# A change to a kernel

A Trainium2 kernel in raw Bass. Each change is traced through the code before it is run; then its result is given, and at the end why.

## The inputs

From the reference program:

~~~python
kernel_name = 'mk_flamingo_gated_d2_seqx_r8_1b48c5'
~~~

The reference program's inputs, by name, type and shape:

~~~text
x: float32 [8, 128, 128]
ctx_1024: float32 [8, 77, 128]
g_xattn: float32 [2]
g_ffn: float32 [2]
L0_xattn_wq: float32 [128, 128]
L0_xattn_wk: float32 [64, 128]
L0_xattn_wv: float32 [64, 128]
L0_xattn_wo: float32 [128, 128]
L0_xattn_ln_gamma: float32 [128]
L0_xattn_ln_beta: float32 [128]
L0_ffn_router_w: float32 [128, 8]
L0_ffn_w1: float32 [8, 128, 256]
L0_ffn_w2: float32 [8, 256, 128]
L1_xattn_Wq: float32 [128, 128]
L1_xattn_bq: float32 [128]
L1_xattn_Wk: float32 [128, 128]
L1_xattn_bk: float32 [128]
L1_xattn_Wv: float32 [128, 128]
L1_xattn_bv: float32 [128]
L1_xattn_Wo: float32 [128, 128]
L1_xattn_bo: float32 [128]
L1_ffn_gate_w1: float32 [128, 128]
L1_ffn_gate_b1: float32 [128]
L1_ffn_gate_w2: float32 [8, 128]
L1_ffn_gate_b2: float32 [8]
L1_ffn_W1: float32 [512, 128]
L1_ffn_b1: float32 [512]
L1_ffn_W2: float32 [128, 512]
L1_ffn_b2: float32 [128]
L1_ffn_TW1: float32 [8, 512, 128]
L1_ffn_Tb1: float32 [8, 512]
L1_ffn_TW2: float32 [8, 128, 512]
L1_ffn_Tb2: float32 [8, 128]
~~~

## The kernel

This version passes the check below. Parts that the changes do not touch are left out, as marked.

~~~python
from contextlib import ExitStack
import math
import concourse.bass as bass
from concourse import mybir
F32 = mybir.dt.float32
ACT = mybir.ActivationFunctionType
ALU = mybir.AluOpType
AX = mybir.AxisListType
B, TOK, D = 8, 128, 128
NK = 77
H, HD, KVH = 16, 8, 8
E0, F0 = 8, 256
E1, F1 = 8, 512
R = D // E1
NJ = D // R
CK0, CK1 = F0 // 128, F1 // 128
WAVES = 2
WB = B // WAVES
WT = WB * TOK
MB = 2
EXPERTS = WAVES * E0
AHEAD = 2
HG = 4
NGR = H // HG
HALVES, SIDES = 2, 2
NC, CH = 3, 103
KEYS = HG * NK
ROOM = NC * CH
VW = HG * HD + HG
STEPS = B * HALVES
AHEAD_A = 4
LAG = 2
PRING = 4
TURN_O = LAG + 2
LOOP = STEPS + TURN_O
MAGIC = 1.5 * 2.0 ** 23
ROWS = 3 * D + 4
C_ROWSEL = 128
C_RANK = C_ROWSEL + R
C_MASK4 = C_RANK + 8
C_KB0 = C_MASK4 + HG
C_MV32 = C_KB0 + 1
C_MV4 = C_MV32 + NC * HG * HD
C_KBM = C_MV4 + NC * HG
C_ALL = C_KBM + HG
W_Q, W_K, W_V, W_O, W_ALL = 0, 256, 512, 640, 768
NORMS = ["ctx0", ("q0", 0), ("q0", 1), ("mid0", 0), ("rms0", 0), ("moe", 0), ("mid0", 1), ("rms0", 1), ("moe", 1),
         ("q1", 0), ("q1", 1), ("ffn1", 0), ("ffn1", 1), ("ffn1", 2), ("ffn1", 3)]
NORM_FORM = {"ctx0": (1.0 / D, 1e-6), "q0": (1.0 + 1e-6, 1e-11), "mid0": (1.0, 1e-5), "rms0": (1.0 / D, 1e-6),
             "moe": (1.0, 1e-5), "q1": (1.0, 1e-5), "ffn1": (1.0, 1e-5)}
VALUES_AT = {4: (0, 1), 5: (2, 3), 8: (4, 5), 11: (6, 7)}
MASKS_AT = [3, 5, 8, 9]
Q0_TURN, Q0_MAKE = 1, 2
POST_STEP = 2 * (WB - 1) + TURN_O
FFN_STEP = 7
UPS = {5: 0, 6: 1}
def build(nc, io):
    ctx = ExitStack()
    with ctx:
        def sb(name, shape, dt=F32):
            return ctx.enter_context(nc.sbuf_tensor(name, shape, dt))
        sems = {}
        def sem(name):
            if name not in sems:
                sems[name] = ctx.enter_context(nc.semaphore(name))
            return sems[name]
        rings = {r: [ctx.enter_context(nc.psum_tensor(f"ps_{r}{i}", [128, 512], F32)) for i in range(2)]
                 for r in "to"}
        for r in "as":
            rings[r] = [ctx.enter_context(nc.psum_tensor(f"ps_{r}", [128, 2, 512], F32))]
        place = {}
        taken = {r: 0 for r in rings}
        fulls = {(r, i): 0 for r in rings for i in range(len(rings[r]))}
        def open_bank(pe, key, ring, signalled=True):
            n = len(rings[ring])
            i = taken[ring] % n
            place[key] = (ring, i, taken[ring] // n, fulls[ring, i])
            taken[ring] += 1
            fulls[ring, i] += signalled
            if place[key][2]:
                pe.wait_ge(bank_free(key), place[key][2])
            return bank(key)
        def bank(key):
            r, i, _, _ = place[key]
            return rings[r][i]
        def bank_full(key):
            r, i, _, _ = place[key]
            return sem(f"full_{r}{i}")
        def bank_free(key):
            r, i, _, _ = place[key]
            return sem(f"free_{r}{i}")
        def wait_full(eng, key):
            eng.wait_ge(bank_full(key), place[key][3] + 1)
        def wait_read(eng, key):
            eng.wait_ge(bank_free(key), place[key][2] + 1)
# ... lines 96 to 98 left out
        y4 = sb("y4", [128, B, ROOM])
# ... lines 100 to 110 left out
        w0q = sb("w0q", [128, W_ALL])
# ... lines 112 to 115 left out
        w1 = sb("w1", [128, W_ALL])
# ... lines 117 to 131 left out
        def early_room(p, n):
            room[0] += n
            return early[0:p, room[0] - n:room[0]]
        kblk = [early_room(128, HALVES * B * ROOM).rearrange("p (a b s) -> p a b s", a=HALVES, b=B),
                sb("kblk1", [128, HALVES, B, ROOM])]
        y = early_room(NK, B * D).rearrange("p (b d) -> p b d", b=B)
        kraw = early_room(128, WAVES * HALVES * KEYS)
        w0 = kraw[:, 0:W_ALL]
        kraw = kraw.rearrange("p (n s) -> p n s", n=WAVES * HALVES)
        vm = [sb(f"vm{i}", [CH, B, NC, NGR, VW]) for i in range(2)]
        q2 = sb("q2", [128, HALVES, B * TOK])
        mx = sb("mx", [128, 3, HALVES, 128])
        p32 = sb("p32", [128, PRING, SIDES, NC * TOK])
        hT = p32[:, :, :, :].rearrange("p n r f -> p (n r f)")[:, 0:2 * CK0 * WT].rearrange(
            "p (n c t) -> p n c t", n=2, c=CK0)
        oT = sb("oT", [128, 2, HALVES * TOK])
        rden = sb("rden", [128, NGR, HG])
        lin = sb("lin", [128, WAVES, WB, D])
        mid = sb("mid", [128, WAVES, WB, D])
        linT = sb("linT", [128, B * TOK])
        st = sb("st", [128, len(NORMS), WB, 6])
        mv = sb("mv", [128, len(NORMS), WB, 2])
        sq = sb("sq", [128, len(NORMS), 8])
        nin = sb("nin", [128, len(NORMS), 8])
        rstd = sb("rstd", [128, len(NORMS), 8])
        amax = sb("amax", [128, len(NORMS), 8])
        am1 = sb("am1", [128, 8])
        am2 = sb("am2", [128, 8])
        comb = sb("comb", [128, len(NORMS), 8])
        inv = sb("inv", [128, len(NORMS), 8])
        magic = sb("magic", [128, 1])
# ... lines 163 to 184 left out
        block = ctx.enter_context(nc.Block())
        def batches(w):
            return range(w * WB, (w + 1) * WB)
        def lin_of(b):
            return lin[:, b // WB, b % WB, :]
        def flat(v):
            return v.rearrange("t b d -> t (b d)")
        def tokens(b):
            return slice(b * TOK, (b + 1) * TOK)
        def side(r):
            return slice(64 * r, 64 * (r + 1))
        @block.tensor
        def _(pe):
            def turn(key, ring, tiles):
                p = open_bank(pe, key, ring)
                for dst, src, n in tiles(p):
                    ins = pe.transpose(dst, src, ident[0:n, 0:n])
                ins.then_inc(bank_full(key), 1)
            def product(key, ring, terms):
                p = open_bank(pe, key, ring)
                for out, lhsT, rhs in terms(p):
                    ins = pe.matmul(out, lhsT, rhs, start=True, stop=True)
                ins.then_inc(bank_full(key), 1)
            def turn_context(layer, i):
                src = y if layer else yq
                if layer == 0:
                    pe.wait_ge(sem("yq"), i + 1)
                turn((f"y{layer}T", i), "t",
                     lambda p: [(p[:, k * NK:(k + 1) * NK], src[:, i * WB + k, :], NK) for k in range(WB)])
            def keys(layer, a, i, ring):
                weights = w1 if layer else w0q
                wait_read(pe, (f"y{layer}T", i))
                col = W_K + 128 * a
                product((f"k{layer}", a, i), ring,
                        lambda p: [(p[:, 0:WB * NK].rearrange("p (b s) -> p b s", b=WB), weights[:, col:col + 128],
                                    y4[:, i * WB:(i + 1) * WB, 0:NK])])
            def context_values(layer, b, ring):
                weights = w1 if layer else w0q
                wait_read(pe, (f"y{layer}T", b // WB))
                product((f"v{layer}", b), ring,
                        lambda p: [(p[0:CH, c * 128:(c + 1) * 128], y4[:, b, c * CH:(c + 1) * CH],
                                    weights[:, W_V:W_O]) for c in range(NC)])
            def turn_wave(key, src):
                turn(key, "t", lambda p: [(p[:, k * TOK:(k + 1) * TOK], src[:, k, :], 128) for k in range(WB)])
            def turn_queries(layer, w):
                pe.wait_ge(sem(f"lin_q{layer}"), w + 1)
                turn_wave((f"q{layer}T", w), lin[:, w, :, :])
            def queries(layer, w):
                wait_read(pe, (f"q{layer}T", w))
                weights = w1 if layer else w0q
                for a in range(HALVES):
                    product((f"q{layer}", w, a), "t",
                            lambda p: [(p[:, :], weights[:, W_Q + 128 * a:W_Q + 128 * (a + 1)],
                                        linT[:, w * WT:(w + 1) * WT])])
            def wait_keys(layer, a, i):
                if layer:
                    pe.wait_ge(sem("k1_masked"), 2 * i + a + 1)
                else:
                    wait_read(pe, ("k0", a, i))
            def scores_for_max(layer, n):
                b, a = n // HALVES, n % HALVES
                wait_read(pe, (f"q{layer}", b // WB, a))
                wait_keys(layer, a, b // WB)
                product((f"A{layer}", b, a), "a",
                        lambda p: [(p[:, r, 0:KEYS], q2[side(r), a, tokens(b)], kblk[layer][side(r), a, b, 0:KEYS])
                                   for r in range(SIDES)])
            def turn_maxima(layer, b):
                for a in range(HALVES):
                    wait_read(pe, (f"A{layer}", b, a))
                turn((f"m{layer}", b), "t",
                     lambda p: [(p[:, a * 128:(a + 1) * 128], mx[:, b % 3, a, :], 128) for a in range(HALVES)])
            def scores(layer, n):
                b, a = n // HALVES, n % HALVES
                wait_read(pe, (f"m{layer}", b))
                product((f"S{layer}", n), "s",
                        lambda p: [(p[0:CH, r, c * TOK:(c + 1) * TOK],
                                    kblk[layer][side(r), a, b, c * CH:(c + 1) * CH], q2[side(r), a, tokens(b)])
                                   for c in range(NC) for r in range(SIDES)])
            def values(layer, n):
                b, a = n // HALVES, n % HALVES
                key = (f"O{layer}", b)
                if n == 0:
                    pe.wait_ge(sem("sums_column"), NC * (layer + 1))
                if a == 0:
                    open_bank(pe, key, "o", signalled=False)
                    wait_read(pe, (f"v{layer}", b))
                wait_read(pe, (f"S{layer}", n))
                o = bank(key)
                for c in range(NC):
                    for r in range(SIDES):
                        ins = pe.matmul(o[64 * r:64 * r + VW, a * TOK:(a + 1) * TOK],
                                        vm[layer][:, b, c, SIDES * a + r, :],
                                        p32[0:CH, n % PRING, r, c * TOK:(c + 1) * TOK],
                                        start=(c == 0), stop=(c == NC - 1), skip_group_check=True)
                ins.then_inc(sem("pv_done"), 1)
            def turn_outputs(layer, b):
                wait_read(pe, (f"O{layer}", b))
                turn((f"oT{layer}", b), "t",
                     lambda p: [(p[:, a * 128:(a + 1) * 128], oT[:, b % 2, tokens(a)], 128) for a in range(HALVES)])
# ... lines 284 to 296 left out
            def turn_post0(w):
                pe.wait_ge(sem("lin_post0"), w + 1)
                turn_wave(("post0T", w), lin[:, w, :, :])
            def post0(w):
                wait_read(pe, ("post0T", w))
                product(("post0", w), "t",
                        lambda p: [(p[:, k * TOK:(k + 1) * TOK], linT[:, tokens(b)], w0q[:, W_O:W_ALL])
                                   for k, b in enumerate(batches(w))])
            def turn_post1(m):
                for k in range(MB):
                    wait_read(pe, ("oT1", m * MB + k))
                turn(("post1T", m), "t",
                     lambda p: [(p[:, k * TOK:(k + 1) * TOK], attn[:, m * MB + k, :], 128) for k in range(MB)])
            def post1(m):
                wait_read(pe, ("post1T", m))
                product(("post1", m), "t",
                        lambda p: [(p[:, k * TOK:(k + 1) * TOK], linT[:, tokens(m * MB + k)], w1[:, W_O:W_ALL])
                                   for k in range(MB)])
            def turn_experts(w):
                pe.wait_ge(sem("lin_moe"), w + 1)
                turn_wave(("moeT", w), lin[:, w, :, :])
            def route(w):
                wait_read(pe, ("moeT", w))
                product(("router", w), "t",
                        lambda p: [(p[:, k * E0:(k + 1) * E0], linT[:, tokens(w * WB + k)], router[:, :])
                                   for k in range(WB)])
            def hidden(n):
                w, e = n // E0, n % E0
                if e == 0:
                    wait_read(pe, ("moeT", w))
                product(("h", n), "as"[n % 2],
                        lambda p: [(p[:, c, :], moe1[:, e, c * 128:(c + 1) * 128], linT[:, w * WT:(w + 1) * WT])
                                   for c in range(CK0)])
            def expert_out(n):
                wait_read(pe, ("h", n))
                p = open_bank(pe, ("y", n), "o")
                for k in range(WB):
                    for c in range(CK0):
                        ins = pe.matmul(p[:, k * D:(k + 1) * D], hT[:, n % 2, c, k * TOK:(k + 1) * TOK],
                                        moe2[:, n % E0, c, :], start=(c == 0), stop=(c == CK0 - 1))
                ins.then_inc(bank_full(("y", n)), 1)
            def turn_ffn(m):
                pe.wait_ge(sem("lin_ffn1"), m + 1)
                turn(("ffnT", m), "t",
                     lambda p: [(p[:, k * TOK:(k + 1) * TOK], lin_of(m * MB + k), 128) for k in range(MB)])
            def ffn_gate(m):
                wait_read(pe, ("ffnT", m))
                product(("gate", m), "t", lambda p: [(p[:, 0:MB * TOK], gate1[:, :],
                                                      linT[:, m * MB * TOK:(m + 1) * MB * TOK])])
            pe.wait_ge(sem("constants"), 1)
            pe.wait_ge(sem("wsum"), 1)
            product("wsum", "t", lambda p: [(p[:, 0:4], ones[:, :], wsum[:, :])])
            pe.wait_ge(sem("loaded_const"), 16)
            turn_context(0, 0)
            pe.wait_ge(sem("w0q"), 1)
            for a in range(HALVES):
                keys(0, a, 0, "o")
            turn_queries(0, 0)
            queries(0, 0)
            turn_context(0, 1)
            context_values(0, 0, "o")
            for n in range(HALVES):
                scores_for_max(0, n)
            context_values(0, 1, "o")
            turn_maxima(0, 0)
            for n in range(HALVES, AHEAD_A):
                scores_for_max(0, n)
            def beside_layer0(i):
                if i % 2 == 0 and 2 <= i // 2 + 2 < B:
                    context_values(0, i // 2 + 2, "t")
                if i == Q0_TURN:
                    turn_queries(0, 1)
                if i == Q0_MAKE:
                    queries(0, 1)
                if i < HALVES:
                    keys(0, i, 1, "o")
                if i == POST_STEP + 3:
                    turn_post0(0)
                if i == POST_STEP + 4:
                    post0(0)
                if i == POST_STEP + 6:
                    turn_experts(0)
            attention(0, beside_layer0)
            for name in ("router", "moe1", "moe2", "w1"):
                pe.wait_ge(sem("loaded_" + name), 16)
            route(0)
            for n in range(AHEAD):
                hidden(n)
            for n in range(EXPERTS):
# ... lines 386 to 388 left out
                if n == E0 + 5:
                    scores_for_max(1, 1)
                if n + AHEAD < EXPERTS:
                    hidden(n + AHEAD)
                if n == 0:
                    turn_context(1, 0)
                if n == 1:
                    for a in range(HALVES):
                        keys(1, a, 0, "t")
                if n == 2:
                    turn_post0(1)
                if n == 3:
                    post0(1)
                if n == 4:
                    turn_experts(1)
                if n == 5:
                    route(1)
                if n in VALUES_AT:
                    for b in VALUES_AT[n]:
                        context_values(1, b, "t")
                if n == E0 - 2:
                    turn_context(1, 1)
                if n == E0 - 1:
                    for a in range(HALVES):
                        keys(1, a, 1, "t")
                if n == E0 + 1:
                    turn_queries(1, 0)
                if n == E0 + 2:
                    queries(1, 0)
# ... lines 418 to 444 left out
            def mixed(i):
                for c in range(2):
                    wait_read(pe, ("mix", (i + 1) * NJ // 2 - 2 + c))
            def ffn_up(b):
                product(("u", b), "o",
                        lambda p: [(p[:, c * TOK:(c + 1) * TOK], mw[:, 0, b, c * 128:(c + 1) * 128],
                                    linT[:, tokens(b)]) for c in range(CK1)])
# ... lines 452 to 484 left out
        def _(sp):
            def load(name, dst, src):
                sp.dma_start(dst, src).then_inc(sem("loaded_" + name), 16)
            load("y", y[:, :, :], io["ctx"].rearrange("b s d -> s b d"))
            load("w0", w0[:, :], io["w0"])
            load("x", x[:, :, :], io["x"].rearrange("b t d -> t b d"))
            load("const", const[:, :], io["const"])
            load("rows", rows[:, :], io["rows"].partition_broadcast(128))
            load("w1", w1[:, :], io["w1"])
            load("bias1", bias1[:, :], io["bias1"])
            load("router", router[:, :], io["router"])
            load("moe1", moe1[:, :, :], io["moe1"])
            load("moe2", moe2[:, :, :, :], io["moe2"])
            load("gate1", gate1[:, :], io["gate1"])
            load("gatec", gatec[:, :], io["gatec"])
            load("gate2", gate2[:, :], io["gate2"])
            load("gaug_b", gaug_b[:, :], io["gaug_b"])
            load("tb", tb[:, :], io["tb"])
            load("base0", base[0][:, :], io["base0"])
            load("base1", base[1][:, :], io["base1"])
            load("tw0", tw[0][:, :, :], io["tw0"])
            load("tw1", tw[1][:, :, :], io["tw1"])
            for b in range(B):
                wait_read(sp, ("out", b))
                sp.dma_start(io["out"][b], x[:, b, :]).then_inc(sem("stored"), 16)
            sp.wait_ge(sem("stored"), 16 * B)
        @block.gpsimd
        def _(pool):
            count = [0]
            def link(ins):
                count[0] += 1
                ins.then_inc(sem("pool_chain"), 1)
                pool.wait_ge(sem("pool_chain"), count[0])
            given = {k: n + 1 for n, k in enumerate(k for k in NORMS if k[0] not in ("c", "rms0"))}
            def inverse_root(key):
                i = norm_no[key]
                kind = key if isinstance(key, str) else key[0]
                scale, eps = NORM_FORM[kind]
                n, p = (8, NK) if kind == "ctx0" else (MB if kind == "ffn1" else WB, 128)
                if kind in ("ctx0", "rms0"):
                    pool.wait_ge(sem("squares"), 1 if kind == "ctx0" else 2 + key[1])
                    src = sq[0:p, i, 0:n]
                else:
                    pool.wait_ge(sem("variance"), given[key])
                    src = mv[0:p, i, 0:n, 1]
                link(pool.tensor_scalar(nin[0:p, i, 0:n], src, scale, eps, ALU.mult, ALU.add))
                pool.tensor_tensor(rstd[0:p, i, 0:n], nin[0:p, i, 0:n], neghalf[0:p, 0:n],
                                   ALU.pow).then_inc(sem("rstd"), 1)
            def routed(w):
                pool.wait_ge(sem("gap"), w + 1)
                pool.tensor_tensor(ediff[:, w, :], euler[:, :], gap[:, w, :], ALU.pow).then_inc(sem("ediff"), 1)
            def add_bias(w):
                pool.wait_ge(sem("lin_q1"), w + 1)
                pool.wait_ge(sem("tgbo"), 1)
                xw = x[:, w * WB:(w + 1) * WB, :]
                pool.tensor_tensor(xw, xw, tgbo[:, :].unsqueeze(1).to_broadcast([128, WB, D]), ALU.add).then_inc(
                    sem("bias_added"), 1)
            pool.memset(magic[:, :], MAGIC)
            pool.memset(neghalf[:, :], -0.5)
            pool.memset(euler[:, :], math.e)
            pool.memset(ones[:, :], 1.0).then_inc(sem("constants"), 1)
            pool.wait_ge(sem("constants"), 1)
            inverse_root("ctx0")
            pool.wait_ge(sem("loaded_const"), 16)
            for v in vm:
                for c in range(NC):
                    pool.tensor_copy(v[:, :, c, :, HG * HD:VW],
                                     mv4[:, c, :].unsqueeze(1).unsqueeze(1).to_broadcast([CH, B, NGR, HG])).then_inc(
                                         sem("sums_column"), 1)
            inverse_root(("q0", 0))
            inverse_root(("q0", 1))
            inverse_root(("mid0", 0))
            inverse_root(("rms0", 0))
            inverse_root(("moe", 0))
            inverse_root(("mid0", 1))
            routed(0)
            for n in range(EXPERTS):
                if n == 0:
                    inverse_root(("rms0", 1))
                if n == 3:
                    inverse_root(("moe", 1))
# ... lines 566 to 573 left out
            for m in range(B // MB):
                inverse_root(("ffn1", m))
            wait_read(pool, "gaug")
            pool.tensor_copy(gtok[:, :, :], gaug[:, :].unsqueeze(2).to_broadcast([E1 + 1, B, TOK])).then_inc(
                sem("gtok"), 1)
        @block.scalar
        def _(act):
            def move(key, dst, src, scale=1.0, bias=0.0):
                wait_full(act, key)
                act.activation(dst, src, ACT.Identity, bias=bias, scale=scale).then_inc(bank_free(key), 1)
            def turned_context(layer, i):
                key = (f"y{layer}T", i)
                move(key, y4[:, i * WB:(i + 1) * WB, 0:KEYS].rearrange("p b (h s) -> p b h s", h=HG),
                     bank(key)[:, 0:WB * NK].rearrange("p (b s) -> p b s", b=WB).unsqueeze(2).to_broadcast(
                         [128, WB, HG, NK]))
            def mask_keys0(a, i):
                key = ("k0", a, i)
                wait_full(act, key)
                for h in range(HG):
                    ins = act.activation(
                        kblk[0][:, a, i * WB:(i + 1) * WB, h * NK:(h + 1) * NK],
                        bank(key)[:, 0:WB * NK].rearrange("p (b s) -> p b s", b=WB), ACT.Identity,
                        scale=mask4[:, h:h + 1], bias=kbm[:, h:h + 1])
                ins.then_inc(bank_free(key), 1)
            def keys1(a, i):
                key = ("k1", a, i)
                wait_full(act, key)
                act.activation(kraw[:, 2 * i + a, :], bank(key)[:, 0:KEYS], ACT.Identity,
                               bias=bias1[:, 2 + a:3 + a]).then_inc(bank_free(key), 1)
                wait_read(act, key)
            def mask_keys1(n, h):
                i, a = n // HALVES, n % HALVES
                ins = act.activation(
                    kblk[1][:, a, i * WB:(i + 1) * WB, h * NK:(h + 1) * NK],
                    kraw[:, n, :].rearrange("p (b s) -> p b s", b=WB), ACT.Copy, scale=mask4[:, h:h + 1])
                if h == HG - 1:
                    ins.then_inc(sem("k1_masked"), 1)
            def turned(key, w, bias=0.0):
                move((key, w), linT[:, w * WT:(w + 1) * WT], bank((key, w))[:, :], bias=bias)
            def queries(layer, w):
                for a in range(HALVES):
                    key = (f"q{layer}", w, a)
                    move(key, q2[:, a, w * WT:(w + 1) * WT], bank(key)[:, :],
                         scale=HD ** -0.5 if layer else 1.0, bias=bias_q[:, a:a + 1] if layer else 0.0)
            def squares(src, dst, key, n, p):
                i = norm_no[key]
                for k in range(n):
                    ins = act.activation(dst(k), src(k), ACT.Square, accum_out=sq[0:p, i, k:k + 1])
                ins.then_inc(sem("squares"), 1)
            def round_tiles(dst, src, key, tiles, p, scales):
                i = norm_no[key]
                act.wait_ge(sem("quant_scales"), scales)
                for k in tiles:
                    ins = act.activation(dst(k), src(k), ACT.Identity, scale=comb[0:p, i, k:k + 1],
                                         bias=magic[0:p, 0:1])
                ins.then_inc(sem("rounded"), 1)
            def attention(layer, beside):
                for i in range(LOOP):
# ... lines 632 to 639 left out
                    if LAG <= i < STEPS + LAG and (i - LAG) % 2:
# ... lines 641 to 644 left out
                        key = (f"O{layer}", b)
                        act.activation(oT[:, b % 2, :], bank(key)[:, 0:HALVES * TOK], ACT.Identity).then_inc(
                            bank_free(key), 1)
                    beside(i)
            def hidden(n):
                if n >= EXPERTS:
                    return
                if n >= AHEAD:
                    wait_full(act, ("y", n - AHEAD))
                wait_full(act, ("h", n))
                act.activation(hT[:, n % 2, :, :], bank(("h", n))[:, :, :], ACT.Silu).then_inc(bank_free(("h", n)), 1)
            def squares_post(w):
                act.wait_ge(sem("centred"), w + 1)
                squares(lambda k: mid[:, w, k, :], lambda k: lin[:, w, k, :], ("rms0", w), WB, 128)
            def turned_group(key, m, bias=0.0):
                move((key, m), linT[:, m * MB * TOK:(m + 1) * MB * TOK], bank((key, m))[:, 0:MB * TOK], bias=bias)
            def ffn_gate(m):
                key = ("gate", m)
                wait_full(act, key)
                for k in range(MB):
                    b = m * MB + k
                    ins = act.activation(relu_out[:, k * TOK:(k + 1) * TOK], bank(key)[:, k * TOK:(k + 1) * TOK],
                                         ACT.Relu, bias=gatec[:, 0:1], accum_out=hs[:, b:b + 1])
                ins.then_inc(bank_free(key), 1)
                wait_read(act, key)
# ... lines 670 to 683 left out
            def beside_layer0(i):
                if i == 1:
                    mask_keys0(1, 1)
                if i == Q0_TURN:
                    turned("q0T", 1)
                if i == Q0_MAKE:
                    queries(0, 1)
                if i == POST_STEP + 1:
                    squares_post(0)
                if i == POST_STEP + 3:
                    turned("post0T", 0)
                if i == POST_STEP + 6:
                    turned("moeT", 0)
# ... lines 697 to 700 left out
            for n in range(EXPERTS):
# ... lines 702 to 705 left out
                if n == 1:
                    act.wait_ge(sem("loaded_bias1"), 16)
                    act.activation(bias_q[:, :], bias1[:, 0:HALVES], ACT.Copy, scale=HD ** -0.5).then_inc(
                        sem("scaled_bq"), 1)
                    act.wait_ge(sem("scaled_bq"), 1)
                    for a in range(HALVES):
                        keys1(a, 0)
                if n == 2:
                    turned("post0T", 1)
                if n == 4:
                    turned("moeT", 1)
                if n == E0 - 2:
                    turned_context(1, 1)
                if n == E0 - 1:
                    for a in range(HALVES):
                        keys1(a, 1)
                if n in MASKS_AT:
                    for h in range(HG):
                        mask_keys1(MASKS_AT.index(n), h)
                if n == E0 + 1:
                    turned("q1T", 0)
                if n == E0 + 2:
                    queries(1, 0)
            act.wait_ge(sem("loaded_gatec"), 16)
            act.activation(spare[:, :], tg[:, 0:2], ACT.Exp)
            def beside_layer1(i):
# ... lines 732 to 759 left out
        def _(dve):
            count = [0]
            def link(ins):
                count[0] += 1
                ins.then_inc(sem("dve_chain"), 1)
                dve.wait_ge(sem("dve_chain"), count[0])
            given = [0]
            def statistics(key, src, n=WB):
                i = norm_no[key]
                for k in range(n):
                    ins = dve.bn_stats(st[:, i, k, :], src(k))
                link(ins)
                for k in range(n):
                    ins = dve.bn_aggr(mv[:, i, k, :], st[:, i, k, :])
                ins.then_inc(sem("variance"), 1)
                given[0] += 1
                dve.wait_ge(sem("variance"), given[0])
            scales = [0]
            def quant_scales(key, p, n):
                i = norm_no[key]
                dve.wait_ge(sem("rstd"), i + 1)
                link(dve.tensor_tensor(am1[0:p, 0:n], amax[0:p, i, 0:n], rstd[0:p, i, 0:n], ALU.mult))
                link(dve.tensor_scalar(am1[0:p, 0:n], am1[0:p, 0:n], 1e-5, None, ALU.max))
                link(dve.reciprocal(am2[0:p, 0:n], am1[0:p, 0:n]))
                link(dve.tensor_scalar(inv[0:p, i, 0:n], am1[0:p, 0:n], 1.0 / 127.0, None, ALU.mult))
                scales[0] += 1
                dve.scalar_tensor_tensor(out=comb[0:p, i, 0:n], in0=am2[0:p, 0:n], scalar=127.0,
                                         in1=rstd[0:p, i, 0:n], op0=ALU.mult, op1=ALU.mult).then_inc(
                                             sem("quant_scales"), 1)
                dve.wait_ge(sem("quant_scales"), scales[0])
            def dequantise(tile, key, tiles, p, done, rounds):
                i = norm_no[key]
                dve.wait_ge(sem("rounded"), rounds)
                for k in tiles:
                    ins = dve.tensor_scalar(tile(k), tile(k), -MAGIC, inv[0:p, i, k:k + 1], ALU.add, ALU.mult)
                ins.then_inc(sem(done), 1)
            def quantise(dst, src, key, done):
                i = norm_no[key]
                for k in range(WB):
                    ins = dve.tensor_scalar(dst(k), src(k), comb[:, i, k:k + 1], MAGIC, ALU.mult, ALU.add)
                link(ins)
                for k in range(WB):
                    ins = dve.tensor_scalar(dst(k), dst(k), -MAGIC, inv[:, i, k:k + 1], ALU.add, ALU.mult)
                ins.then_inc(sem(done), 1)
            def mask_keys0(a, i):
                key = ("k0", a, i)
                wait_full(dve, key)
                for h in range(HG):
                    ins = dve.tensor_scalar(
                        kblk[0][:, a, i * WB:(i + 1) * WB, h * NK:(h + 1) * NK],
                        bank(key)[:, 0:WB * NK].rearrange("p (b s) -> p b s", b=WB), kb0, mask4[:, h:h + 1],
                        ALU.add, ALU.mult)
                ins.then_inc(bank_free(key), 1)
            def mask_values(layer, b):
                key = (f"v{layer}", b)
                wait_full(dve, key)
                dve.tensor_tensor(
                    vm[layer][:, b, :, :, 0:HG * HD],
                    bank(key)[0:CH, 0:NC * 128].rearrange("p (c g e) -> p c g e", c=NC, g=NGR),
                    mv32.unsqueeze(2).to_broadcast([CH, NC, NGR, HG * HD]), ALU.mult).then_inc(bank_free(key), 1)
            def normalise(key, dst, src, n=WB):
                i = norm_no[key]
                dve.wait_ge(sem("rstd"), i + 1)
                for k in range(n):
                    ins = dve.tensor_scalar(dst(k), src(k), mv[:, i, k, 0:1], rstd[:, i, k:k + 1],
                                            ALU.subtract, ALU.mult)
                return ins
            def x_tile(w):
                return lambda k: x[:, w * WB + k, :]
            def lin_tile(w):
                return lambda k: lin[:, w, k, :]
            def maxima(layer, n):
                b, a = n // HALVES, n % HALVES
                key = (f"A{layer}", b, a)
                wait_full(dve, key)
                dve.tensor_reduce(
                    mx[:, b % 3, a, :].rearrange("t (r c) -> t r c", r=SIDES)[:, :, 32:32 + HG],
                    bank(key)[:, :, 0:KEYS].rearrange("t r (h s) -> t r h s", h=HG), AX.X, ALU.max,
                    negate=True).then_inc(bank_free(key), 1)
            def shift_queries(layer, b):
                key = (f"m{layer}", b)
                wait_full(dve, key)
                v = q2[:, :, tokens(b)]
                dve.tensor_tensor(v, bank(key)[:, 0:HALVES * TOK].rearrange("p (a t) -> p a t", a=HALVES), v,
                                  ALU.add).then_inc(bank_free(key), 1)
            def outputs(layer, b):
                key = (f"oT{layer}", b)
                wait_full(dve, key)
                v = bank(key)[:, 0:HALVES * TOK].rearrange("t (g c) -> t g c", g=NGR)
                link(dve.reciprocal(rden[:, :, :], v[:, :, HG * HD:VW]))
                dve.tensor_tensor(attn[:, b, :].rearrange("t (g h d) -> t g h d", g=NGR, h=HG),
                                  v[:, :, 0:HG * HD].rearrange("t g (h d) -> t g h d", h=HG),
                                  rden[:, :, :].unsqueeze(3).to_broadcast([128, NGR, HG, HD]), ALU.mult).then_inc(
                                      bank_free(key), 1)
                wait_read(dve, key)
            def attention(layer, beside):
                for i in range(LOOP):
                    if i + AHEAD_A < STEPS:
                        maxima(layer, i + AHEAD_A)
                    if i % 2 == 0 and i // 2 + 1 < B:
                        shift_queries(layer, i // 2 + 1)
                    if i >= TURN_O and (i - TURN_O) % 2 == 0:
                        outputs(layer, (i - TURN_O) // 2)
                    beside(i)
            def residual(key, first, n, gate):
                wait_full(dve, key)
                xs = flat(x[:, first:first + n, :])
                dve.scalar_tensor_tensor(out=xs, in0=bank(key)[:, 0:n * D], scalar=tg[:, gate:gate + 1], in1=xs,
                                         op0=ALU.mult, op1=ALU.add).then_inc(bank_free(key), 1)
                wait_read(dve, key)
# ... lines 870 to 882 left out
            def post_scaled(w):
                i = norm_no[("mid0", w)]
                dve.wait_ge(sem("rstd"), i + 1)
                for k in range(WB):
                    ins = dve.scalar_tensor_tensor(out=mid[:, w, k, :], in0=mid[:, w, k, :],
                                                   scalar=rstd[:, i, k:k + 1], in1=beta, op0=ALU.mult, op1=ALU.add)
                ins.then_inc(sem("centred"), 1)
                dve.wait_ge(sem("centred"), w + 1)
                i = norm_no[("rms0", w)]
                link(dve.tensor_reduce(amax[:, i, 0:WB], mid[:, w, :, :], AX.X, ALU.max, apply_absolute_value=True))
            def post_scales(w):
                quant_scales(("rms0", w), 128, WB)
            def post_quantised(w):
                quantise(lin_tile(w), lambda k: mid[:, w, k, :], ("rms0", w), "lin_post0")
            def wide_e(v):
                return v.unsqueeze(2).to_broadcast([128, WB, E0])
            def experts_statistics(w):
                residual(("post0", w), w * WB, WB, 0)
                statistics(("moe", w), x_tile(w))
            def experts_norm(w):
                normalise(("moe", w), lin_tile(w), x_tile(w)).then_inc(sem("lin_moe"), 1)
            def route(w):
                rk = ("router", w)
                wait_full(dve, rk)
                dve.tensor_copy(logit[:, :, :], bank(rk)[:, 0:WB * E0].rearrange("t (b e) -> t b e", b=WB)).then_inc(
                    bank_free(rk), 1)
                wait_read(dve, rk)
                rank_b = rank.unsqueeze(1).to_broadcast([128, WB, E0])
                for pick, (lg, oh) in enumerate(((logit, oh1), (lg2, oh2))):
                    m, r = mm[:, 2 * pick, :], mm[:, 2 * pick + 1, :]
                    link(dve.tensor_reduce(m, lg[:, :, :], AX.X, ALU.max))
                    link(dve.tensor_tensor(code[:, :, :], lg[:, :, :], wide_e(m), ALU.is_equal))
                    link(dve.tensor_tensor(code[:, :, :], code[:, :, :], rank_b, ALU.mult))
                    link(dve.tensor_reduce(r, code[:, :, :], AX.X, ALU.max))
                    link(dve.tensor_tensor(oh[:, :, :], code[:, :, :], wide_e(r), ALU.is_equal))
                    if pick == 0:
                        link(dve.scalar_tensor_tensor(out=lg2[:, :, :], in0=oh1[:, :, :], scalar=-3.0e38,
                                                      in1=logit[:, :, :], op0=ALU.mult, op1=ALU.add))
                dve.tensor_tensor(gap[:, w, :], mm[:, 2, :], mm[:, 0, :], ALU.subtract).then_inc(sem("gap"), 1)
            def route_weights(w):
                dve.wait_ge(sem("ediff"), w + 1)
                link(dve.tensor_scalar(mm[:, 4, :], ediff[:, w, :], 1.0, None, ALU.add))
                link(dve.reciprocal(mm[:, 5, :], mm[:, 4, :]))
                link(dve.tensor_scalar(mm[:, 5, :], mm[:, 5, :], tg[:, 2:3], None, ALU.mult))
                link(dve.tensor_tensor(mm[:, 6, :], mm[:, 5, :], ediff[:, w, :], ALU.mult))
                link(dve.tensor_tensor(oh1[:, :, :], oh1[:, :, :], wide_e(mm[:, 5, :]), ALU.mult))
                link(dve.tensor_tensor(oh2[:, :, :], oh2[:, :, :], wide_e(mm[:, 6, :]), ALU.mult))
                dve.tensor_tensor(cw[:, w, :, :], oh1[:, :, :], oh2[:, :, :], ALU.add).then_inc(
                    sem("expert_weights"), 1)
            def add_expert(n):
                w, e = n // E0, n % E0
                if e == 0:
                    dve.wait_ge(sem("expert_weights"), w + 1)
                wait_full(dve, ("y", n))
                for k, b in enumerate(batches(w)):
                    ins = dve.scalar_tensor_tensor(out=x[:, b, :], in0=bank(("y", n))[:, k * D:(k + 1) * D],
                                                   scalar=cw[:, w, k, e:e + 1], in1=x[:, b, :], op0=ALU.mult,
                                                   op1=ALU.add)
                ins.then_inc(bank_free(("y", n)), 1)
                wait_read(dve, ("y", n))
            def queries_start(w):
                statistics(("q1", w), x_tile(w))
            def queries_norm(w):
                normalise(("q1", w), lin_tile(w), x_tile(w)).then_inc(sem("lin_q1"), 1)
            def ffn_statistics(m):
                residual(("post1", m), m * MB, MB, 1)
                statistics(("ffn1", m), lambda k: x[:, m * MB + k, :], MB)
            def ffn_norm(m):
                normalise(("ffn1", m), lambda k: lin_of(m * MB + k), lambda k: x[:, m * MB + k, :], MB).then_inc(
                    sem("lin_ffn1"), 1)
# ... lines 953 to 967 left out
            wait_full(dve, "wsum")
            dve.tensor_scalar(wsc[:, :], bank("wsum")[:, 0:4], 1.0 / (D * D), 1e-5, ALU.mult, ALU.max).then_inc(
                bank_free("wsum"), 1)
            wait_read(dve, "wsum")
# ... lines 972 to 974 left out
            def centre(w):
                i = norm_no[("q0", w)]
                for k in range(WB):
                    ins = dve.tensor_scalar(mid[:, w, k, :], x_tile(w)(k), mv[:, i, k, 0:1], None, ALU.subtract)
                link(ins)
            def centre_scales(w):
                i = norm_no[("q0", w)]
                link(dve.tensor_reduce(amax[:, i, 0:WB], mid[:, w, :, :], AX.X, ALU.max, apply_absolute_value=True))
                quant_scales(("q0", w), 128, WB)
            centre(0)
            centre_scales(0)
            dequantise(lambda k: yq[:, k, :], "ctx0", range(WB), NK, "yq", 1)
            for i, (a, b) in enumerate(w0part):
                ins = dve.tensor_scalar(w0q[:, a:b], w0[:, a:b], winv[:, i:i + 1], MAGIC, ALU.mult, ALU.add)
            link(ins)
            link(dve.tensor_scalar(w0q[:, :], w0q[:, :], -MAGIC, -1.0, ALU.add, ALU.max))
            for i, (a, b) in enumerate(w0part):
                ins = dve.tensor_scalar(w0q[:, a:b], w0q[:, a:b], 1.0, wsc[:, i:i + 1], ALU.min, ALU.mult)
            ins.then_inc(sem("w0q"), 1)
            dequantise(lin_tile(0), ("q0", 0), range(WB), 128, "lin_q0", 3)
            dequantise(lambda k: yq[:, k, :], "ctx0", range(WB, B), NK, "yq", 2)
            wait_full(dve, ("q0T", 0))
            dve.tensor_copy(linT[:, 0:WT], bank(("q0T", 0))[:, :]).then_inc(bank_free(("q0T", 0)), 1)
            dve.wait_ge(sem("loaded_const"), 16)
            mask_keys0(0, 0)
            statistics(("q0", 1), x_tile(1))
            mask_values(0, 0)
            maxima(0, 0)
            centre(1)
            maxima(0, 1)
            mask_values(0, 1)
            shift_queries(0, 0)
            maxima(0, 2)
            centre_scales(1)
            maxima(0, 3)
            dve.wait_ge(sem("loaded_rows"), 16)
            dve.wait_ge(sem("tanh_gates"), 1)
            def beside_layer0(i):
                if i % 2 == 0 and 2 <= i // 2 + 2 < B:
                    mask_values(0, i // 2 + 2)
                if i == 0:
                    quantise(lin_tile(1), lambda k: mid[:, 1, k, :], ("q0", 1), "lin_q0")
                    mask_keys0(0, 1)
                if i == Q0_MAKE + 1:
                    dve.tensor_scalar(tgbo[:, :], bo, tg[:, 1:2], None, ALU.mult).then_inc(sem("tgbo"), 1)
                if i >= TURN_O and (i - TURN_O) % 2 == 0:
                    post_batch((i - TURN_O) // 2)
                if i == POST_STEP + 1:
                    post_scaled(0)
                if i == POST_STEP + 2:
                    post_scales(0)
                    post_quantised(0)
                if i == POST_STEP + 5:
                    experts_statistics(0)
                    experts_norm(0)
# ... lines 1030 to 1033 left out
            for n in range(EXPERTS):
                add_expert(n)
                if n == 0:
                    post_scales(1)
                    post_quantised(1)
                if n == 3:
                    experts_statistics(1)
                if n == 4:
                    experts_norm(1)
                if n == 5:
                    route(1)
                if n in VALUES_AT:
                    for b in VALUES_AT[n]:
                        mask_values(1, b)
                if n == 6:
                    route_weights(1)
                if n == E0 - 1:
                    queries_start(0)
                if n == E0:
                    queries_norm(0)
                if n == E0 + 3:
                    maxima(1, 0)
                if n == E0 + 5:
# ... lines 1057 to 1062 left out
            def beside_layer1(i):
                if i == 0:
                    queries_norm(1)
                for m in range(B // MB - 1):
                    step = FFN_STEP + 2 * MB * m
                    if i == step + 1:
                        if m == 0:
                            dve.wait_ge(sem("bias_added"), WAVES)
                        ffn_statistics(m)
                    if i == step + 2:
                        ffn_norm(m)
# ... lines 1074 to 1104 left out
def kernel(**inputs):
# ... lines 1106 to 1111 left out
    def halves(w):
        out = _np.zeros((w.shape[0], HALVES, SIDES, 64), _np.float32)
        out[:, :, :, 0:32] = w.reshape(w.shape[0], HALVES, SIDES, 32)
        return out.reshape(w.shape[0], HALVES * SIDES * 64)
    def per_head(w):
        return _np.repeat(w.reshape(KVH, HD, D), H // KVH, axis=0).reshape(H * HD, D)
    const = _np.zeros((128, C_ALL), _np.float32)
    const[:, :128] = _np.eye(128)
    const[:, C_ROWSEL:C_RANK] = _np.tile(_np.eye(R), (E1, 1))
# ... lines 1121 to 1160 left out
    io = {k: nc.dram_tensor("in_" + k, a.shape, _mybir.dt.from_np(a.dtype), kind="ExternalInput").ap()
          for k, a in arrays.items()}
    io["out"] = nc.dram_tensor("out", (B, TOK, D), F32, kind="ExternalOutput").ap()
# ... lines 1164 to 1167 left out
~~~

## The check

Each version is built for the chip and then run in the instruction-level simulator with its race detector on. The run must end, and the outputs must be finite and agree with the reference within bounds. A version can fail by a data race, a semaphore race, a deadlock, NaN or inf, wrong values, a read of memory that it has not written, or a refusal by the build. The simulator fills memory that was never written with NaN and refuses most reads of bytes that still belong to an earlier tile. The race detector takes semaphore waits and drains, with what follows from them, as order. Queue order serves between TensorE's matmuls and transposes, except in the row-tile case below; on another engine it does not order a compute instruction's write after an earlier compute instruction's read, whatever the distance. It also counts as data races, when nothing orders them, two engines on one PSUM bank and 32-partition quadrant, reads included; two matmuls from different row tiles of one tiling mode into one bank and quadrant; and two Pool instructions in which different Q7 cores both read or both write the same 16 partitions, the cores being counted from each operand's start partition. A wait on an engine's compute instruction covers its earlier compute instructions. Most reads of SBUF or PSUM bytes last written under another tensor's name are refused, padding included.

## Change 1, to the kernel above

~~~diff
--- before.py
+++ after.py
@@ -48,7 +48,9 @@
          ("q1", 0), ("q1", 1), ("ffn1", 0), ("ffn1", 1), ("ffn1", 2), ("ffn1", 3)]
 NORM_FORM = {"ctx0": (1.0 / D, 1e-6), "q0": (1.0 + 1e-6, 1e-11), "mid0": (1.0, 1e-5), "rms0": (1.0 / D, 1e-6),
              "moe": (1.0, 1e-5), "q1": (1.0, 1e-5), "ffn1": (1.0, 1e-5)}
-VALUES_AT = {4: (0, 1), 5: (2, 3), 8: (4, 5), 11: (6, 7)}
+VALUES_AT = [1, E0]
+RUNS = [(h, c, max(h * NK, c * CH), min((h + 1) * NK, (c + 1) * CH)) for h in range(HG) for c in range(NC)]
+RUNS = [run for run in RUNS if run[2] < run[3]]
 MASKS_AT = [3, 5, 8, 9]
 Q0_TURN, Q0_MAKE = 1, 2
 POST_STEP = 2 * (WB - 1) + TURN_O
@@ -138,7 +140,10 @@
         kraw = early_room(128, WAVES * HALVES * KEYS)
         w0 = kraw[:, 0:W_ALL]
         kraw = kraw.rearrange("p (n s) -> p n s", n=WAVES * HALVES)
-        vm = [sb(f"vm{i}", [CH, B, NC, NGR, VW]) for i in range(2)]
+        vm = [sb("vm0", [CH, B, NC, NGR, VW]),
+              sb("vm1", [CH, NC, B, NGR, VW])[:, :, :, :, :].rearrange("p c b g e -> p b c g e")]
+        vtok = vm[0][0:NK, :, :, :, :].rearrange("s b c g e -> s (b c g e)")[:, 0:B * D].rearrange(
+            "s (b g e) -> s b g e", b=B, g=NGR)
         q2 = sb("q2", [128, HALVES, B * TOK])
         mx = sb("mx", [128, 3, HALVES, 128])
         p32 = sb("p32", [128, PRING, SIDES, NC * TOK])
@@ -218,12 +223,16 @@
                 product((f"k{layer}", a, i), ring,
                         lambda p: [(p[:, 0:WB * NK].rearrange("p (b s) -> p b s", b=WB), weights[:, col:col + 128],
                                     y4[:, i * WB:(i + 1) * WB, 0:NK])])
-            def context_values(layer, b, ring):
-                weights = w1 if layer else w0q
-                wait_read(pe, (f"y{layer}T", b // WB))
-                product((f"v{layer}", b), ring,
+            def context_values(b, ring):
+                wait_read(pe, ("y0T", b // WB))
+                product(("v0", b), ring,
                         lambda p: [(p[0:CH, c * 128:(c + 1) * 128], y4[:, b, c * CH:(c + 1) * CH],
-                                    weights[:, W_V:W_O]) for c in range(NC)])
+                                    w0q[:, W_V:W_O]) for c in range(NC)])
+            def values_by_key(i):
+                wait_read(pe, ("y1T", i))
+                product(("v1", i), "t",
+                        lambda p: [(p[0:NK, k * D:(k + 1) * D], y4[:, b, 0:NK], w1[:, W_V:W_O])
+                                   for k, b in enumerate(batches(i))])
             def turn_wave(key, src):
                 turn(key, "t", lambda p: [(p[:, k * TOK:(k + 1) * TOK], src[:, k, :], 128) for k in range(WB)])
             def turn_queries(layer, w):
@@ -267,7 +276,10 @@
                     pe.wait_ge(sem("sums_column"), NC * (layer + 1))
                 if a == 0:
                     open_bank(pe, key, "o", signalled=False)
-                    wait_read(pe, (f"v{layer}", b))
+                    if layer:
+                        pe.wait_ge(sem(f"spread_values{b // WB}"), 16 * len(RUNS))
+                    else:
+                        wait_read(pe, ("v0", b))
                 wait_read(pe, (f"S{layer}", n))
                 o = bank(key)
                 for c in range(NC):
@@ -354,16 +366,16 @@
             turn_queries(0, 0)
             queries(0, 0)
             turn_context(0, 1)
-            context_values(0, 0, "o")
+            context_values(0, "o")
             for n in range(HALVES):
                 scores_for_max(0, n)
-            context_values(0, 1, "o")
+            context_values(1, "o")
             turn_maxima(0, 0)
             for n in range(HALVES, AHEAD_A):
                 scores_for_max(0, n)
             def beside_layer0(i):
                 if i % 2 == 0 and 2 <= i // 2 + 2 < B:
-                    context_values(0, i // 2 + 2, "t")
+                    context_values(i // 2 + 2, "t")
                 if i == Q0_TURN:
                     turn_queries(0, 1)
                 if i == Q0_MAKE:
@@ -395,6 +407,8 @@
                 if n == 1:
                     for a in range(HALVES):
                         keys(1, a, 0, "t")
+                if n in VALUES_AT:
+                    values_by_key(VALUES_AT.index(n))
                 if n == 2:
                     turn_post0(1)
                 if n == 3:
@@ -403,9 +417,6 @@
                     turn_experts(1)
                 if n == 5:
                     route(1)
-                if n in VALUES_AT:
-                    for b in VALUES_AT[n]:
-                        context_values(1, b, "t")
                 if n == E0 - 2:
                     turn_context(1, 1)
                 if n == E0 - 1:
@@ -504,6 +515,13 @@
             load("base1", base[1][:, :], io["base1"])
             load("tw0", tw[0][:, :, :], io["tw0"])
             load("tw1", tw[1][:, :, :], io["tw1"])
+            sp.wait_ge(sem("v1_cleared"), NC)
+            for i in range(WAVES):
+                wait_read(sp, ("v1", i))
+                for h, c, f0, f1 in RUNS:
+                    sp.dma_start(vm[1][f0 - c * CH:f1 - c * CH, i * WB:(i + 1) * WB, c, :, h * HD:(h + 1) * HD],
+                                 vtok[f0 - h * NK:f1 - h * NK, i * WB:(i + 1) * WB, :, h * HD:(h + 1) * HD]).then_inc(
+                                     sem(f"spread_values{i}"), 16)
             for b in range(B):
                 wait_read(sp, ("out", b))
                 sp.dma_start(io["out"][b], x[:, b, :]).then_inc(sem("stored"), 16)
@@ -553,6 +571,8 @@
                                          sem("sums_column"), 1)
             inverse_root(("q0", 0))
             inverse_root(("q0", 1))
+            for c in range(NC):
+                pool.memset(vm[1][:, :, c, :, 0:HG * HD], 0.0).then_inc(sem("v1_cleared"), 1)
             inverse_root(("mid0", 0))
             inverse_root(("rms0", 0))
             inverse_root(("moe", 0))
@@ -582,10 +602,14 @@
                 wait_full(act, key)
                 act.activation(dst, src, ACT.Identity, bias=bias, scale=scale).then_inc(bank_free(key), 1)
             def turned_context(layer, i):
-                key = (f"y{layer}T", i)
-                move(key, y4[:, i * WB:(i + 1) * WB, 0:KEYS].rearrange("p b (h s) -> p b h s", h=HG),
+                key, n = (f"y{layer}T", i), 1 if layer else HG
+                move(key, y4[:, i * WB:(i + 1) * WB, 0:n * NK].rearrange("p b (h s) -> p b h s", h=n),
                      bank(key)[:, 0:WB * NK].rearrange("p (b s) -> p b s", b=WB).unsqueeze(2).to_broadcast(
-                         [128, WB, HG, NK]))
+                         [128, WB, n, NK]))
+            def values_by_key(i):
+                key = ("v1", i)
+                move(key, vtok[:, i * WB:(i + 1) * WB, :, :],
+                     bank(key)[0:NK, :].rearrange("s (b g e) -> s b g e", b=WB, g=NGR))
             def mask_keys0(a, i):
                 key = ("k0", a, i)
                 wait_full(act, key)
@@ -719,6 +743,8 @@
                 if n == E0 - 1:
                     for a in range(HALVES):
                         keys1(a, 1)
+                if n in VALUES_AT:
+                    values_by_key(VALUES_AT.index(n))
                 if n in MASKS_AT:
                     for h in range(HG):
                         mask_keys1(MASKS_AT.index(n), h)
@@ -810,11 +836,11 @@
                         bank(key)[:, 0:WB * NK].rearrange("p (b s) -> p b s", b=WB), kb0, mask4[:, h:h + 1],
                         ALU.add, ALU.mult)
                 ins.then_inc(bank_free(key), 1)
-            def mask_values(layer, b):
-                key = (f"v{layer}", b)
+            def mask_values(b):
+                key = ("v0", b)
                 wait_full(dve, key)
                 dve.tensor_tensor(
-                    vm[layer][:, b, :, :, 0:HG * HD],
+                    vm[0][:, b, :, :, 0:HG * HD],
                     bank(key)[0:CH, 0:NC * 128].rearrange("p (c g e) -> p c g e", c=NC, g=NGR),
                     mv32.unsqueeze(2).to_broadcast([CH, NC, NGR, HG * HD]), ALU.mult).then_inc(bank_free(key), 1)
             def normalise(key, dst, src, n=WB):
@@ -998,11 +1024,11 @@
             dve.wait_ge(sem("loaded_const"), 16)
             mask_keys0(0, 0)
             statistics(("q0", 1), x_tile(1))
-            mask_values(0, 0)
+            mask_values(0)
             maxima(0, 0)
             centre(1)
             maxima(0, 1)
-            mask_values(0, 1)
+            mask_values(1)
             shift_queries(0, 0)
             maxima(0, 2)
             centre_scales(1)
@@ -1011,7 +1037,7 @@
             dve.wait_ge(sem("tanh_gates"), 1)
             def beside_layer0(i):
                 if i % 2 == 0 and 2 <= i // 2 + 2 < B:
-                    mask_values(0, i // 2 + 2)
+                    mask_values(i // 2 + 2)
                 if i == 0:
                     quantise(lin_tile(1), lambda k: mid[:, 1, k, :], ("q0", 1), "lin_q0")
                     mask_keys0(0, 1)
@@ -1042,9 +1068,6 @@
                     experts_norm(1)
                 if n == 5:
                     route(1)
-                if n in VALUES_AT:
-                    for b in VALUES_AT[n]:
-                        mask_values(1, b)
                 if n == 6:
                     route_weights(1)
                 if n == E0 - 1:
~~~

### Trace

1. The diff, in order:
- `VALUES_AT = [1, E0]` is [1, 8]. `RUNS` lists the overlaps of heads and chunks.
- `vm[1]` keeps its size but is stored [CH, NC, B, NGR, VW] and viewed in the old order. `vtok` is a view of vm0, partitions 0:77, elements 0:1024.
- PE: `context_values` serves layer 0 only. `values_by_key(i)` fills one "t" bank, and layer 1 `values` waits on `spread_values{0,1}`.
- SP: one wait on `v1_cleared`, then copies from vtok to vm1.
- Pool: three memsets of vm1.
- ACT: the layer 1 y4 write shrinks to 77 columns, and there is a new copy from PSUM to vtok.
- DVE: the layer 1 `mask_values` are gone.

2. RUNS by hand. NK=77, CH=103:
- (0,0,0,77), (1,0,77,103), (1,1,103,154), (2,1,154,206), (2,2,206,231), (3,2,231,308): six runs.
- Destination partitions `f0 - c*CH`: 0:77, 77:103, 0:51, 51:103, 0:25, 25:102.
- Source partitions `f0 - h*NK`: 0:77, 0:26, 26:77, 0:52, 52:77, 0:77.
- Lengths agree: 77, 26, 51, 52, 25, 77. Inside each chunk the destinations are disjoint. Row 102 of chunk 2 (key 308) gets no copy and relies on the memset.

3. Are the values the same as before? The old form multiplied row f by `mv32`, leaving head h's eight columns where f falls in head h's 77 keys. The new form puts key f-77h of head h into columns 8h:8h+8 of every group, and zero elsewhere. The matmul `y4[:, b, 0:NK]` against `w1[:, W_V:W_O]` yields 128 columns, split as g=4 by e=32, the split of the old `"p (c g e)"`. The fill of mv32 is in left-out lines of `kernel`; its use as a mask implies ones. Layout agrees.

4. Views. VW=36, so vm0 holds 8*3*4*36 = 3456 elements per partition, and 1024 fit. vtok strides are 128, 32, 1. In vm1, b steps 144 and g steps 36, so 4*36=144 and the two merge. The copy is partitions, 16 runs, 8 contiguous floats on both sides. Partition moves come from dim 0 alone, as the Trainium skill's SBUF page demands, and a DMA may start at partition 77 or 51. Descriptors number at most 77*16 in all, far below 65,535 per engine. The memset [103, 8, 4, 32] is SBUF only, legal for Pool. `vm[layer][:, b, c, SIDES * a + r, :]` still gives 36 contiguous elements.

5. Who else holds vm0 when ACT writes vtok? Elements 0:1024 cover batches 0, 1 and part of 2 of layer 0's values.
- Readers: PE matmuls in `attention(0, ...)`, issued before the expert loop. ACT does `wait_full(act, ("v1", 0))`, incremented by a later PE matmul, so the earlier reads are covered.
- Writers: DVE `mask_values` reaches PE through `wait_read(pe, ("v0", b))`. Pool's sum columns of vm0 are the first three increments, and PE waits `NC * (layer + 1)` = 3. Both are therefore before ACT's write.
- Later readers of vm0: layer 1 `values` uses `vm[1]`. Closed. The name is still vm0, so no foreign-name read arises.

6. Could the second wave write over what the first copies read? Wave 0 holds elements 0:512, wave 1 holds 512:1024. ACT's write at n=8 and the SP reads of wave 0 are disjoint even if in flight together.

7. Is every byte of vtok written before it is copied? `move(key, vtok[:, i*WB:(i+1)*WB, :, :], ...)` covers 77 partitions by 512. The bank holds p[0:77, 0:512], four matmuls of 128 columns. Each start=True clears bits but not data, and nothing accumulates across them. SP waits `wait_read(sp, ("v1", i))`; `place` has that key, because the tensor block is traced first. ACT's increment sits on the copy itself.

8. Memset against copies. Pool increments `v1_cleared` three times and SP waits for `NC`=3, before any copy. Memset columns 0:32 do not touch the sum columns 32:36. Pool operands all start at partition 0, so each Q7 core keeps its own partitions. PE's layer 1 wait on the sum columns is for 6, the full count. The zeros reach PE through Pool, SP's wait, the DMA and `spread_values`. Ordered.

9. Completion counts. Six copies share one semaphore and may finish in any order. The Trainium skill's DMA page warns that an intermediate value proves nothing. The only wait is for `16 * len(RUNS)` = 96, the whole total, and wave 1 has its own semaphore. No partial count is used. For b=0..3 the index is 0, for b=4..7 it is 1; both are repeated harmlessly.

10. y4. Layer 1 now writes only 0:77 of each batch, so 77:308 keeps layer 0 data. Layer 1 readers printed are `keys`, with `0:NK`, and `values_by_key`, with `0:NK`. The broadcast with h=1 gives [128,4,1,77] on both sides. Overwrite order: `turn_context(1, 0)` follows all layer 0 `context_values` on PE, and ACT waits for its bank full. At n=8 `values_by_key(1)` waits for ("y1T", 1), made at n=6.

11. The "t" ring. PE opens y1T0 at n=0, k, k, v1 at n=1, post0T at 2, post0 at 3, moeT at 4, router at 5, y1T1 at 6, k, k at 7, v1 at 8, q1T at 9.
- v1,0 takes the bank of k(0,0), freed by ACT `keys1(0, 0)`, which ACT issues before its own `values_by_key(0)`.
- post0T (n=2) needs k(1,0) freed, also by ACT at n=1.
- post0 (n=3) needs v1,0 freed, again ACT at n=1.
- v1,1 needs k(0,1), freed by ACT at n=7; q1T needs k(1,1) likewise.
Each full and free pair has one increment, serialized by the open waits, so no wait can be met by another use. ACT order at n=8 is its unseen `hidden` lines, then values, then the masks. PE issues its `hidden` before `values_by_key` as well. No cycle appears.

12. Removed blocks. DVE's `mask_values(1, b)` at 4, 5, 8, 11 held the frees of the old v1 banks. Their waiters, `wait_read(pe, ("v1", b))` and the ring opens, went with them. No printed caller passes the old two arguments: all layer 0 calls became `mask_values(b)` and `context_values(b, ring)`.

13. SP's queue. All loads, w1 and moe2 included, are issued before the new waits. Outputs come after layer 1, so holding SP until n=8 starves nothing. The final `stored` count is separate.

14. Weighing. Space is unchanged. Left out in part: `attention`, `beside_layer1`, and the allocations after `magic`, where an unseen use of vm0 cannot be judged. The riskiest new access is ACT's write into vm0 through vtok, closed by `wait_full(act, key)` behind PE's layer 0 reads. Next is the PE read of vm1, closed by the 96-count wait. No fault was found; the forecast is a pass.

Verdict before the run: it passes the check (chance of passing: 87 in 100).

### Result

The version passed the check. It also gave the right result on a Trainium2 chip.

## Why change 1 passed

A near version failed with a semaphore race:

~~~text
SemaphoreRace: PE (I-940) waits for semaphore $131 spread_values >= 96, which can be met by SP (I-1560) (incremented it to 16), SP (I-1561) (incremented it to 32), SP (I-1562) (incremented it to 48), SP (I-1563) (incremented it to 64), SP (I-1564) (incremented it to 80), SP (I-1565) (incremented it to 96) and also by SP (I-1567) (incremented it to 112), SP (I-1568) (incremented it to 128), SP (I-1569) (incremented it to 144), SP (I-1570) (incremented it to 160), SP (I-1571) (incremented it to 176), SP (I-1572) (incremented it to 192): on hardware the wait may pass after either.
~~~

From that version to this one:

~~~diff
--- before.py
+++ after.py
@@ -278,5 +278,5 @@
                     open_bank(pe, key, "o", signalled=False)
                     if layer:
-                        pe.wait_ge(sem("spread_values"), 16 * len(RUNS) * (b // WB + 1))
+                        pe.wait_ge(sem(f"spread_values{b // WB}"), 16 * len(RUNS))
                     else:
                         wait_read(pe, ("v0", b))
@@ -522,5 +522,5 @@
                     sp.dma_start(vm[1][f0 - c * CH:f1 - c * CH, i * WB:(i + 1) * WB, c, :, h * HD:(h + 1) * HD],
                                  vtok[f0 - h * NK:f1 - h * NK, i * WB:(i + 1) * WB, :, h * HD:(h + 1) * HD]).then_inc(
-                                     sem("spread_values"), 16)
+                                     sem(f"spread_values{i}"), 16)
             for b in range(B):
                 wait_read(sp, ("out", b))
~~~

The easiest place to break is the completion count of the twelve copies on the SP queue: six `RUNS` for each of two waves. SP issues wave 1 after `wait_read(sp, ("v1", 1))`, which waits for ACT's write of `vtok`, not for wave 0's copies. Both waves can therefore be in flight together.

Here each wave counts on its own semaphore, `sem(f"spread_values{i}")`, and PE waits for `16 * len(RUNS)` = 96. That is all six increments of that wave, so their order cannot matter.

The near version put all twelve on `spread_values` and waited for `16 * len(RUNS) * (b // WB + 1)`, which is 96 for wave 0. Its message says that PE (I-940) can be met by I-1560 to I-1565 (16 to 96) and also by I-1567 to I-1572 (112 to 192).

The deciding rule is in the message, and the Trainium skill's DMA page states it for the chip. Two DMAs in flight on one semaphore can satisfy a wait before the earlier has landed, because completion is not FIFO per issuing engine. PE could then read `vm[1]` rows still holding the memset zeros. Such a wrong read on a chip was not run.

The trace in hindsight. The forecast was right. Step 9 decided it: six copies, one wait for the full 96, and a separate semaphore for wave 1. It did not spell out that SP's only wait between the waves is on ACT's write of `vtok`, not on wave 0's copies, but that separate semaphore is the line that closes the risk.

The recount agrees: six runs, 432 elements per batch in vm0, and the "t" ring turns of step 11.

Step 3 inferred from its use as a mask that `mv32` holds ones, its fill being in left-out lines of `kernel`; the pass supports the values. Step 14 left unseen uses of vm0 open; the simulator pass shows no such conflict there, and the chip run gave the right result.

To carry over. When a change issues several groups of DMAs from one queue and a consumer waits for one group, check that no other group in flight increments the same semaphore, and that the wait equals the group's full total.
